# A change to a kernel

A Trainium2 kernel in raw Bass. Each change is traced through the code before it is run; then its result is given, and at the end why.

## The kernel

This version passes the check below. Parts that the changes do not touch are left out, as marked.

~~~python
from contextlib import ExitStack
import numpy as np
import concourse.bass as bass
from concourse import mybir
ALU = mybir.AluOpType
ACT = mybir.ActivationFunctionType
AX = mybir.AxisListType
F32 = mybir.dt.float32
BF16 = mybir.dt.bfloat16
P = 128
C = 128
H = W = 56
S = H * W
T = 2 * W
NT = S // T
GT = 4
NG = NT // GT
# ... lines 18 to 22 left out
HD = C // NH
E = 64
HID = 512
OS = 8
TOPK = 8
class Image:
    def __init__(self, idx, half, par):
        self.idx, self.half, self.par = idx, half, par
    def step(self, n):
        idx, par = self.idx + n, (self.par + n) % 2
        half = self.half + (n - par + self.par) // 2
        return Image(idx, half, par)
def wait(eng, sem, value):
    if isinstance(value, int) and value <= 0:
        return
    eng.wait_ge(sem, value)
# ... lines 39 to 51 stand in the diff
                    x1_d, xh_d, gram):
    sems = []
    with ExitStack() as ctx:
        def sb(name, shape, dt=F32):
            return ctx.enter_context(nc.sbuf_tensor(name, shape, dt))
        def ps(name, shape):
            return ctx.enter_context(nc.psum_tensor(name, shape, F32))
        def sem(name):
            s = nc.alloc_semaphore(name)
            sems.append(s)
            return s
# ... lines 63 to 89 left out
        nhalf = sb("nhalf", [T, GT])
        epst = sb("epst", [T, 2, GT])
        st = sb("st", [T, GT, 6])
        mean = [sb(f"mean{i}", [T, GT]) for i in range(2)]
        var = [sb(f"var{i}", [T, GT]) for i in range(2)]
        tmp = sb("tmp", [T, 2, GT])
        rst = [sb(f"rst{i}", [T, GT]) for i in range(2)]
# ... lines 97 to 105 left out
        pG = pO[:, 0, 264:264 + C + 1]
# ... lines 107 to 113 left out
        st_d = sem("st_d"); mo_d = sem("mo_d"); mo2_d = sem("mo2_d"); ag_d = sem("ag_d"); ep_d = sem("ep_d"); rs_d = sem("rs_d"); xn_d = sem("xn_d")
# ... lines 115 to 123 left out
        g_ps = sem("g_ps"); g_sb = sem("g_sb"); g_z = sem("g_z")
        N_CST = 9
        ORDER = [1, 2, 3, 4, 5, 0, 6]
        PROJ = {0: [0, 1], 1: [2], 2: [3], 3: [4], 4: [5], 5: [6]}
# ... lines 128 to 223 left out
        def _(dve):
# ... lines 225 to 240 left out
            rows = ident[0:T, 0:T].rearrange("p (r w) -> p r w", r=2)
# ... lines 242 to 344 left out
        def _(act):
# ... lines 346 to 358 left out
            def evacuate_qk(g, par):
                act.wait_ge(q_ps, g + 1)
                wait(act, s_ps, g - 1)
                act.activation(QT[par][:, 0:NW * L], pX[:, 0:NW * L], ACT.Identity, bias=qsb[:, 0:1],
                               scale=float(HD) ** -0.5).then_inc(q_sb, 1)
# ... lines 364 to 409 left out
        def _(pe):
# ... lines 411 to 461 left out
            def turn_x(n, k, g):
                pe.wait_ge(xn_d, n.idx * NG + k + 1)
# ... lines 464 to 486 left out
            def body(m, prev, main, nxt):
                n, q = m.step(1), m.step(-1)
                g0 = m.idx * NW
                for wi in range(NW):
# ... lines 491 to 506 left out
                    first = isinstance(m.idx, int) and m.idx == 0
                    older = (main and not (first and wi == 0)) or (prev and wi == 0)
                    if older:
                        done = (m.idx - 1) * NG + (PROJ[min(wi - 1, 5)][-1] + 1 if wi else 0)
                        wait(pe, x1_sb, done)
# ... lines 512 to 516 left out
                    if older:
                        wait(pe, g_sb, (m.idx - 1) * UNITS + sum(s <= wi for s in GRAM))
# ... lines 519 to 541 left out
def scan_phase(nc, B, x1_d, xh_d, gram, w_ffnT, v_ffnT, gamma, beta, w_gates, b_gates, dft, kernA, kernB,
               ident_d, ones_d, x3_d):
    NO = B // OS
    SLOTS = 8
    NX = 3
    K = T // SLOTS
    R = K // 2
    N = B * S
    Q = OS // 2
    HC = C // 2
    with ExitStack() as ctx:
        def sb(name, shape, dt=F32):
            return ctx.enter_context(nc.sbuf_tensor("s_" + name, shape, dt))
        def ps(name, shape):
            return ctx.enter_context(nc.psum_tensor("s_" + name, shape, F32))
        def sem(name):
            return ctx.enter_context(nc.semaphore("s_" + name))
        XT = [sb(f"XT{i}", [C, B, T]) for i in range(2)]
        U = [sb(f"U{i}", [C, T, B]) for i in range(2)]
        XQ = [sb(f"XQ{i}", [T, Q, C]) for i in range(2)]
# ... lines 562 to 575 stand in the diff
        sa = sb("sa", [T, HC])
        sc_ = sb("sc_", [T, HC])
        phalf = sb("phalf", [T, HC])
        nhalf = sb("nhalf", [P, C])
        epst = sb("epst", [T, OS])
        eps8 = sb("eps8", [T, HC])
        D = sb("D", [P, T])
        kern = sb("kern", [P, 4 * HC])
# ... lines 584 to 589 left out
        ident = sb("ident", [P, P])
        st = sb("st", [T, OS, 6])
        mean = sb("mean", [T, OS])
        var = sb("var", [T, OS])
# ... lines 594 to 600 stand in the diff
        pN = ps("pN", [P, 512])
        pG = [ps(f"pG{i}", [P, 512]) for i in range(3)]
        cst = sem("cst"); ini = sem("ini"); dch = sem("dch"); pch = sem("pch"); mmc = sem("mmc")
        b3d = sem("b3d"); bres_d = sem("bres_d"); ready = sem("ready"); splt = sem("splt")
        xq_ld = [sem(f"xq_ld{i}") for i in range(2)]
        x2_ld = [sem(f"x2_ld{i}") for i in range(NX)]
        x3_st = sem("x3_st")
        d_ld = sem("d_ld"); d_ps = sem("d_ps")
# ... lines 609 to 625 stand in the diff
        onesm = XNT[:].rearrange("p a b -> p (a b)")[:, 2 * C:3 * C]
        gam = XNT[:].rearrange("p a b -> p (a b)")[:, 3 * C:4 * C]
        bet = XNT[:].rearrange("p a b -> p (a b)")[:, 4 * C:5 * C]
# ... lines 629 to 644 left out
        def math_octet(j, s, conv, late):
            if s == 0:
                return ((j.idx - 1) * NO - 1, 1, j.par, late and NO == SLOTS)
            return ((j.idx - 1) * NO + s - 1, (s - 1) % 2, (j.par + 1) % 2, conv and s <= NO)
        @block.sync
        def _(sp):
            for dst, src in ((wg[:], w_gates), (ident[:], ident_d), (wt, w_ffnT), (vt, v_ffnT), (onesm, ones_d),
                             (gam, gamma.rearrange("(a c) -> a c", a=1).broadcast_to([P, C])),
# ... lines 653 to 656 left out
            for i, kd in enumerate((kernA, kernB)):
                re, im = kd[0], kd[1]
                o = 2 * HC * i
                sp.dma_start(kern[0:L, o:o + HC], re).then_inc(cst, 16)
                sp.dma_start(kern[0:L, o + HC:o + 2 * HC], im).then_inc(cst, 16)
                sp.dma_start(kern[64:64 + L, o:o + HC], im).then_inc(cst, 16)
                sp.dma_start(kern[64:64 + L, o + HC:o + 2 * HC], re).then_inc(cst, 16)
            sp.wait_ge(splt, 5)
            for i in range(3):
                sp.dma_start(b3[i:i + 1, :], bhi[:, i, :]).then_inc(b3d, 16)
            def tokens(dram, b0, n, c):
                return dram[b0:b0 + n, bass.ds(c * T, T), :].rearrange("b t c -> t b c")
            def load_x1(c, s):
                if s:
                    last = s - NX if s >= NX else max(x for x in range(NO) if x % NX == s % NX) - NO
                    wait(sp, dv, (c.idx * NO + last + 1) * NV)
                sp.dma_start(X2[s % NX][:], tokens(x1_d, OS * s, OS, c.idx)).then_inc(x2_ld[s % NX], 16)
            def body(j, prep, scan, conv, late):
                n, c = j.step(1), j.step(-1)
                for s in range(SLOTS):
                    if prep and s < NO:
                        for a in range(2):
                            o = n.idx * NO + s
                            wait(sp, xt_ps, o * 2 + a - 1)
                            sp.dma_start(XQ[a][:], tokens(xh_d, OS * s + Q * a, Q, n.idx)).then_inc(xq_ld[a], 16)
                    if conv and s + 1 < NO:
                        load_x1(c, s + 1)
                    o, par, cpar, there = math_octet(j, s, conv, late)
                    if there:
                        sp.wait_ge(dv, o * NV + NV)
                    if scan and s == 1:
                        sp.dma_start(D[:], dft[bass.ds(j.idx, 1), :, :].rearrange("a p t -> p (a t)")).then_inc(d_ld, 16)
# ... lines 689 to 695 stand in the diff
            sp.wait_ge(x3_st, NT * NO * 16)
        @block.gpsimd
        def _(pool):
            pool.memset(kern[:], 0.0).then_inc(ini, 1)
            pool.memset(nhalf[:], -0.5)
            pool.memset(epst[:], 1e-6)
            pool.memset(twentieth[:], 0.05)
            pool.memset(eps8[:], 1e-8)
# ... lines 704 to 710 stand in the diff
            pool.wait_ge(b3d, 48)
            def body(j, prep, scan, conv, late):
                c = j.step(-1)
                for s in range(SLOTS):
                    if scan and s == SLOTS - 2:
                        pool.wait_ge(raw_d, j.idx + 1)
                        wait(pool, bx_d, (j.idx - 1) * NO)
                        pb = par_b[j.par]
                        pool.tensor_tensor(pb[:, 0:HC], raw[:, 2 * HC:3 * HC], twentieth[:], ALU.mult)
                        pool.tensor_scalar(pb[:, HC:2 * HC], raw[:, 2 * HC:3 * HC], 0.05, None, ALU.mult)
                        pool.tensor_scalar(pb[:, 2 * HC:3 * HC], raw[:, 3 * HC:4 * HC], -0.05, None, ALU.mult)
                        pool.tensor_scalar(pb[:, 3 * HC:4 * HC], raw[:, 3 * HC:4 * HC], 0.05, None,
                                           ALU.mult).then_inc(pb_d, 1)
                        pool.wait_ge(pr_d, j.idx * 3 + 3)
                        pool.tensor_tensor(sa[:], sa[:], eps8[:], ALU.add).then_inc(pm_d, 1)
                        pool.wait_ge(pm_d, j.idx + 1)
                        pool.tensor_tensor(sa[:], sa[:], phalf[:], ALU.pow).then_inc(mag_d, 1)
# ... lines 728 to 737 stand in the diff
            dve.wait_ge(cst, 16 * 16)
            dve.tensor_scalar(brow[:, 0:C], brow[:, 0:C], 2.0, None, ALU.add).then_inc(splt, 1)
            dve.wait_ge(splt, 1)
            dve.tensor_copy(bhi[:, 0, :], brow).then_inc(splt, 1)
            dve.wait_ge(splt, 2)
            dve.tensor_tensor(bres[:, 0, :], brow, bhi[:, 0, :], ALU.subtract).then_inc(bres_d, 1)
            dve.wait_ge(bres_d, 1)
            dve.tensor_copy(bhi[:, 1, :], bres[:, 0, :]).then_inc(splt, 1)
            dve.wait_ge(splt, 3)
            dve.tensor_tensor(bres[:, 1, :], bres[:, 0, :], bhi[:, 1, :], ALU.subtract).then_inc(splt, 1)
            dve.wait_ge(splt, 4)
            dve.tensor_copy(bhi[:, 2, :], bres[:, 1, :]).then_inc(splt, 1)
            for i in range(2):
                o = 2 * HC * i + HC
                w = dve.tensor_scalar(kern[64:P, o:o + HC], kern[64:P, o:o + HC], -1.0, None, ALU.mult)
            w.then_inc(ready, 1)
            dve.tensor_scalar(mb, gram[:, C:C + 1].broadcast_to([P, C]), 1.0 / N, None, ALU.mult).then_inc(dch, 1)
            dve.wait_ge(mmc, 1)
            dve.scalar_tensor_tensor(ee, pG[0][:, 0:C], 1.0 / N, wt, ALU.mult, ALU.mult).then_inc(dch, 1)
            dve.wait_ge(mmc, 2)
            dve.tensor_copy(fld[0], pG[1][:, 0:C]).then_inc(dch, 1)
# ... lines 759 to 762 left out
            dve.scalar_tensor_tensor(fld[3], pG[2][:, 0:C], 1e-5, fld[1], ALU.add, ALU.subtract).then_inc(dch, 1)
            dve.wait_ge(pch, 2)
# ... lines 765 to 770 left out
            dve.tensor_tensor(fld[0], bet, fld[0], ALU.subtract).then_inc(dch, 1)
# ... lines 772 to 775 left out
            dve.tensor_tensor(fld[0], fld[0], ident[:], ALU.mult).then_inc(dch, 1)
            dve.wait_ge(dch, 12)
            dve.tensor_reduce(zb[:], fld[0], AX.X, ALU.add).then_inc(dch, 1)
# ... lines 779 to 795 stand in the diff
                    if scan and s == SLOTS - 2:
                        dve.wait_ge(d_ps, j.idx + 1)
                        wait(dve, pa_d, j.idx * 8)
                        wait(dve, pb_d, j.idx)
                        dve.tensor_copy(raw[:], pN[0:T, 0:4 * HC]).then_inc(raw_d, 1)
                        dve.wait_ge(raw_d, j.idx + 1)
                        dve.tensor_tensor(sa[:], raw[:, 0:HC], raw[:, 0:HC], ALU.mult).then_inc(pr_d, 1)
                        dve.tensor_tensor(sc_[:], raw[:, HC:2 * HC], raw[:, HC:2 * HC], ALU.mult).then_inc(pr_d, 1)
                        dve.wait_ge(pr_d, j.idx * 3 + 2)
# ... lines 805 to 811 stand in the diff
                    def did(w):
# ... lines 813 to 828 stand in the diff
                        dve.wait_ge(x2_ld[s % NX], (c.idx * len(range(s % NX, NO, NX)) + s // NX + 1) * 16)
                    for a_ in range(2):
                        if conv and s < NO:
                            dve.wait_ge(y_ps, oc * 2 + a_ + 1)
                            v = x2[:, Q * a_:Q * a_ + Q, :]
# ... lines 834 to 844 stand in the diff
                        for i in range(OS):
                            w = dve.bn_stats(st[:, i, :], x2[:, i, :])
# ... lines 847 to 919 stand in the diff
                        pa = par_a[j.par]
                        wait(dve, wp_d, (j.idx - 1) * NO)
                        dve.tensor_scalar(sa[:], sa[:], 1e-8, None, ALU.add).then_inc(pa_d, 1)
                        dve.wait_ge(pa_d, b0 + 1)
                        dve.reciprocal(sa[:], sa[:]).then_inc(pa_d, 1)
                        dve.wait_ge(pa_d, b0 + 2)
                        dve.scalar_tensor_tensor(sa[:], sc_[:], 1.0, sa[:], ALU.add, ALU.mult).then_inc(pa_d, 1)
                        dve.wait_ge(pa_d, b0 + 3)
                        k = 0.95 / 4
                        dve.scalar_tensor_tensor(pa[:, 0:HC], raw[:, 0:HC], k, sa[:], ALU.mult, ALU.mult)
                        dve.scalar_tensor_tensor(pa[:, HC:C], raw[:, 0:HC], k, sa[:], ALU.mult, ALU.mult)
                        dve.scalar_tensor_tensor(pa[:, C:3 * HC], raw[:, HC:C], -k, sa[:], ALU.mult, ALU.mult)
                        dve.scalar_tensor_tensor(pa[:, 3 * HC:4 * HC], raw[:, HC:C], k, sa[:], ALU.mult,
                                                 ALU.mult).then_inc(pa_d, 1)
                        dve.wait_ge(pa_d, b0 + 4)
# ... lines 935 to 941 stand in the diff
        def _(act):
# ... lines 943 to 950 stand in the diff
                    o, par, cpar, there = math_octet(j, s, conv, late)
                    oc = c.idx * NO + s
                    conv_s = conv and s < NO
                    def needs(k):
                        act.wait_ge(dv, o * NV + k)
                    for k in range(K):
                        if scan:
                            t = K * s + k
                            if t == 0:
                                wait(act, y_ps, c.idx * NO * 2)
                            act.wait_ge(z_ps, j.idx * T + t + 1)
                            act.activation(U[j.par][:, t, :], pW[t // R % 2][:, B * (t % R):B * (t % R) + B], ACT.Tanh,
                                           bias=zb[:, 0:1], scale=0.5).then_inc(u_sb, 1)
                        if prep and s < NO and k in (2, 4):
                            a = k // 2 - 1
                            act.wait_ge(xt_ps, (n.idx * NO + s) * 2 + a + 1)
# ... lines 967 to 1015 stand in the diff
        def _(pe):
            pe.wait_ge(cst, 16 * 16)
            pe.wait_ge(b3d, 48)
            pe.wait_ge(dch, 1)
            pe.matmul(pG[0][:, 0:C], gram[:, 0:C], wt, start=True, stop=True).then_inc(mmc, 1)
            pe.matmul(pG[1][:, 0:C], mb, wt, start=True, stop=True).then_inc(mmc, 1)
            pe.wait_ge(dch, 2)
            pe.matmul(pG[2][:, 0:C], onesm, ee, start=True, stop=True).then_inc(mmc, 1)
# ... lines 1024 to 1026 left out
            pe.wait_ge(pch, 1)
            pe.wait_ge(dch, 14)
            def inputs(j, r):
                if r == 0:
                    pe.wait_ge(xt_sb, (j.idx + 1) * NO * 2)
# ... lines 1032 to 1034 left out
            def turn_u(c, s, a):
                wait(pe, x2_d, (c.idx * NO + s) * 2 + a)
                for i in range(Q):
                    w = pe.transpose(pY[0:T, C * i:C * i + C], U[c.par][:, :, OS * s + Q * a + i], ident[:])
                w.then_inc(y_ps, 1)
            def body(j, prep, scan, conv, late):
# ... lines 1041 to 1043 left out
                for s in range(SLOTS):
                    oc = c.idx * NO + s
                    conv_s = conv and s < NO
                    for k in range(K):
# ... lines 1048 to 1055 left out
                        if scan and s == SLOTS - 2 and k == 0:
                            pe.wait_ge(d_ld, j.idx * 16 + 16)
                            if conv_s:
                                pe.wait_ge(n_sb, oc * 2)
                            pe.matmul(pN[0:T, 0:4 * HC], D[:], kern[:], start=True, stop=True).then_inc(d_ps, 1)
# ... lines 1061 to 1063 left out
                        if conv_s and k == 1:
                            turn_u(c, s, 1)
                        if conv and s + 1 < NO and k == K - 2:
                            turn_u(c, s + 1, 0)
                        if prep and s < NO and k in (1, 3):
                            a = k // 2
                            o = n.idx * NO + s
                            pe.wait_ge(xq_ld[a], o * 16 + 16)
                            wait(pe, xt_sb, o * 2 + a)
                            if conv:
                                wait(pe, n_sb, oc * 2)
                            for i in range(Q):
# ... lines 1076 to 1088 stand in the diff
                        if conv_s and k >= K - OS:
                            for i in (k - (K - OS),):
                                if i % Q == 0:
                                    pe.wait_ge(n_sb, oc * 2 + i // Q + 1)
                                wait(pe, g_sb, oc * OS + max(i - 2, 0))
                                pe.matmul(pG[i % 3][0:T, 0:3 * C], XNT[:, i, :], wg[:], start=True, stop=False,
                                          skip_group_check=True)
                                pe.matmul(pG[i % 3][0:T, 0:3 * C], ones3[:], b3[:], start=False, stop=True,
                                          skip_group_check=True).then_inc(g_ps, 1)
            chunks(body, pe)
def expert_phase(nc, B, x3_d, gate_wT, gate_b, w1, b1, w2, ident_d, ones_d, wm_d, po_d, ox_d, out):
    NP = B // 2
    G = GT * T
    with ExitStack() as ctx:
        def sb(name, shape, dt=F32):
            return ctx.enter_context(nc.sbuf_tensor("e_" + name, shape, dt))
        def ps(name, shape):
            return ctx.enter_context(nc.psum_tensor("e_" + name, shape, F32))
        def sem(name):
            return ctx.enter_context(nc.semaphore("e_" + name))
        def pairs(body, eng):
# ... lines 1110 to 1121 left out
        with ExitStack() as rt:
            def sb(name, shape, dt=F32):
                return rt.enter_context(nc.sbuf_tensor("r_" + name, shape, dt))
            def ps(name, shape):
                return rt.enter_context(nc.psum_tensor("r_" + name, shape, F32))
            def sem(name):
                return rt.enter_context(nc.semaphore("r_" + name))
# ... lines 1129 to 1140 left out
            st = sb("st", [T, NT, 6])
            mean = [sb(f"mean{o}", [T, NT]) for o in range(2)]
            var = [sb(f"var{o}", [T, NT]) for o in range(2)]
            tmp = sb("tmp", [T, NT])
            rst = [sb(f"rst{o}", [T, NT]) for o in range(2)]
            nhalf = sb("nhalf", [T, NT])
# ... lines 1147 to 1153 left out
            st_d = sem("st_d"); mo_d = sem("mo_d"); ag_d = sem("ag_d"); ep_d = sem("ep_d"); rs_d = sem("rs_d"); xn_d = sem("xn_d")
# ... lines 1155 to 1186 left out
            def _(pool):
                pool.memset(epst[:], 1e-5)
                pool.memset(nhalf[:], -0.5).then_inc(ini, 1)
                pool.wait_ge(ini, 1)
                def body(m, one, two):
                    if one:
                        for o in range(2):
                            b = m.idx * 2 + o
                            pool.wait_ge(ag_d, b + 1)
# ... lines 1196 to 1258 left out
            def _(act):
                act.wait_ge(cst, 80)
                def body(m, one, two):
# ... lines 1262 to 1271 left out
                    if one:
                        for k in range(NG):
# ... lines 1274 to 1280 left out
                            act.activation(Lg[m.par][:, G * k:G * k + G], pL[k % 2][:, 0:G], ACT.Identity,
                                           bias=gb[:, 0:1]).then_inc(l_sb, 1)
# ... lines 1283 to 1321 left out
        with ExitStack() as ex:
            def sb(name, shape, dt=F32):
                return ex.enter_context(nc.sbuf_tensor("x_" + name, shape, dt))
            def ps(name, shape):
                return ex.enter_context(nc.psum_tensor("x_" + name, shape, F32))
            def sem(name):
                return ex.enter_context(nc.semaphore("x_" + name))
            PO = sb("PO", [C, B, E])
            W1 = [sb(f"W1{p}", [C, HID]) for p in range(2)]
            W2 = [sb(f"W2{p}", [P, NH4, C]) for p in range(2)]
# ... lines 1332 to 1388 left out
            def _(act):
                def body(m, one, two):
                    if one:
                        act.wait_ge(h_ps, m.idx + 1)
                        wait(act, z_ps, m.idx - 1)
                        for k in range(NH4):
                            w = act.activation(Hs[m.par][:, k, :], pH[m.par][:, B * k:B * k + B], ACT.Gelu,
                                               bias=B1[m.par][:, k:k + 1])
# ... lines 1397 to 1418 left out
            def sb(name, shape, dt=F32):
                return sc.enter_context(nc.sbuf_tensor("c_" + name, shape, dt))
            def ps(name, shape):
                return sc.enter_context(nc.psum_tensor("c_" + name, shape, F32))
            def sem(name):
                return sc.enter_context(nc.semaphore("c_" + name))
# ... lines 1425 to 1518 left out
def kernel(**inputs):
# ... lines 1520 to 1541 left out
    B = g["x"].shape[0]
# ... lines 1543 to 1554 left out
~~~

## The check

Each version is built for the chip and then run in the instruction-level simulator with its race detector on. The run must end, and the outputs must be finite and agree with the reference within bounds. A version can fail by a data race, a semaphore race, a deadlock, NaN or inf, wrong values, a read of memory that it has not written, or a refusal by the build. The simulator fills memory that was never written with NaN and refuses most reads of bytes that still belong to an earlier tile. The race detector takes semaphore waits and drains, with what follows from them, as order. Queue order serves between TensorE's matmuls and transposes, except in the row-tile case below; on another engine it does not order a compute instruction's write after an earlier compute instruction's read, whatever the distance. It also counts as data races, when nothing orders them, two engines on one PSUM bank and 32-partition quadrant, reads included; two matmuls from different row tiles of one tiling mode into one bank and quadrant; and two Pool instructions in which different Q7 cores both read or both write the same 16 partitions, the cores being counted from each operand's start partition. A wait on an engine's compute instruction covers its earlier compute instructions. Most reads of SBUF or PSUM bytes last written under another tensor's name are refused, padding included.

## Change 1, to the kernel above

~~~diff
--- before.py
+++ after.py
@@ -39,13 +39,13 @@
 def tokens_of(dram, b):
     return dram[bass.ds(b, 1)].rearrange("a (n r) w c -> (a r w) n c", r=2)
 PIECES = 1
-def moments(dve, halves, mean, var, tmp, sem, base, done):
+def moments(dve, halves, mean, var, tmp, sem, base, done, sign=0.5):
     dve.tensor_tensor(mean, halves[:, :, 1], halves[:, :, 4], ALU.add)
     dve.tensor_tensor(tmp, halves[:, :, 1], halves[:, :, 4], ALU.subtract)
     dve.tensor_tensor(var, halves[:, :, 2], halves[:, :, 5], ALU.add).then_inc(sem, 1)
     dve.wait_ge(sem, base + 1)
     dve.scalar_tensor_tensor(tmp, tmp, 0.25, tmp, ALU.mult, ALU.mult)
-    dve.tensor_scalar(mean, mean, 0.5, None, ALU.mult).then_inc(sem, 1)
+    dve.tensor_scalar(mean, mean, sign, None, ALU.mult).then_inc(sem, 1)
     dve.wait_ge(sem, base + 2)
     dve.scalar_tensor_tensor(var, var, 1.0 / C, tmp, ALU.mult, ALU.add).then_inc(done, 1)
 def attention_phase(nc, B, x, w_qkvT, qkv_bias, w_projT, proj_bias, rel_table, mask, ident_d, ones_d,
@@ -562,14 +562,15 @@
         X2 = [sb(f"X2{i}", [T, OS, C]) for i in range(NX)]
         XN = sb("XN", [T, OS, C])
         XNT = sb("XNT", [C, OS, T])
-        TG = [sb(f"TG{i}", [T, OS, 2 * C]) for i in range(2)]
-        Z = sb("Z", [T, OS, C])
-        Dl = sb("Dl", [T, OS, C])
-        BX = sb("BX", [T, OS, C])
-        W2 = sb("W2", [T, OS, C])
-        Wv = sb("Wv", [T, OS, C])
-        IN = sb("IN", [T, OS, C])
-        half = {n: sb(n, [T, OS, HC]) for n in ("t0", "d0", "t1", "d1", "t2", "d2", "q0", "q1", "q2")}
+        TG = [sb(f"TG{i}", [T, 4, OS, HC]) for i in range(2)]
+        Z = sb("Z", [T, 2, OS, HC])
+        Dl = sb("Dl", [T, 2, OS, HC])
+        BX = sb("BX", [T, 2, OS, HC])
+        W2 = sb("W2", [T, 2, OS, HC])
+        Wv = sb("Wv", [T, 2, OS, HC])
+        IN = sb("IN", [T, 2, OS, HC])
+        half = {n: sb(n, [T, OS, HC]) for n in ("d0", "t1", "d1", "t2", "d2")}
+        pairs = {n: sb(n, [T, 2, OS, HC]) for n in ("f0", "f1")}
         par_a = [sb(f"par_a{i}", [T, 5 * HC]) for i in range(2)]
         par_b = [sb(f"par_b{i}", [T, 4 * HC]) for i in range(2)]
         raw = sb("raw", [T, 4 * HC])
@@ -594,7 +595,8 @@
         tmp = sb("tmp", [T, OS])
         twentieth = sb("twentieth", [T, HC])
         rst = sb("rst", [T, OS])
-        cols = sb("cols", [P, 2])
+        nmr = sb("nmr", [T, OS])
+        cols = sb("cols", [P, 3])
         pW = [ps(f"pW{i}", [C, 512]) for i in range(2)]
         pX = ps("pX", [P, 512])
         pY = ps("pY", [P, 512])
@@ -609,17 +611,17 @@
         xt_ps = sem("xt_ps"); xt_sb = sem("xt_sb")
         w_ps = sem("w_ps"); z_ps = sem("z_ps"); u_sb = sem("u_sb")
         y_ps = sem("y_ps"); x2_d = sem("x2_d"); st_d = sem("st_d"); mo_d = sem("mo_d"); ag_d = sem("ag_d"); ep_d = sem("ep_d")
-        rs_d = sem("rs_d"); xn_d = sem("xn_d"); n_ps = sem("n_ps"); n_sb = sem("n_sb")
+        rs_d = sem("rs_d"); pw_d = sem("pw_d"); xn_d = sem("xn_d"); n_ps = sem("n_ps"); n_sb = sem("n_sb")
         g_ps = sem("g_ps"); g_sb = sem("g_sb"); sp_d = sem("sp_d")
         raw_d = sem("raw_d"); pr_d = sem("pr_d"); mag_d = sem("mag_d"); th_d = sem("th_d"); pa_d = sem("pa_d")
         pb_d = sem("pb_d"); pm_d = sem("pm_d")
         bp = sem("bp"); bx_d = sem("bx_d"); wp_d = sem("wp_d"); wv_d = sem("wv_d")
         dv = sem("dv"); am = sem("am")
-        NV = 28
-        NA = 8
-        brow = Z[0:1, :, :].rearrange("p a b -> p (a b)")[:, 0:3 * C]
-        bres = Wv[0:1, :, :].rearrange("p a b -> p (a b)")[:, 0:6 * C].rearrange("p (a b) -> p a b", a=2)
-        bhi = W2[0:1, :, :].rearrange("p a b -> p (a b)")[:, 0:9 * HC].bitcast(BF16).rearrange("p (a b) -> p a b", a=3)
+        NV = 24
+        NA = 7
+        brow = Z[0:1].rearrange("p a b c -> p (a b c)")[:, 0:3 * C]
+        bres = Wv[0:1].rearrange("p a b c -> p (a b c)")[:, 0:6 * C].rearrange("p (a b) -> p a b", a=2)
+        bhi = W2[0:1].rearrange("p a b c -> p (a b c)")[:, 0:9 * HC].bitcast(BF16).rearrange("p (a b) -> p a b", a=3)
         block = ctx.enter_context(nc.Block())
         wt = XNT[:].rearrange("p a b -> p (a b)")[:, 0:C]
         vt = XNT[:].rearrange("p a b -> p (a b)")[:, C:2 * C]
@@ -689,7 +691,7 @@
                     if there:
                         t_, b_ = (c.idx * T - T, OS * (NO - 1)) if s == 0 else (c.idx * T, OS * (s - 1))
                         sp.dma_start(x3_d[b_:b_ + OS, bass.ds(t_, T), :].rearrange("b t c -> t b c"),
-                                     Wv[:]).then_inc(x3_st, 16)
+                                     IN[:].rearrange("t r b c -> t (r b c)").rearrange("t (b c) -> t b c", b=OS)).then_inc(x3_st, 16)
                     if scan and s == SLOTS - 1:
                         load_x1(j, 0)
             chunks(body, sp)
@@ -704,7 +706,8 @@
             pool.memset(phalf[:], 0.5)
             pool.memset(ones3[:], 1.0)
             pool.memset(cols[:, 0:1], 1.0)
-            pool.memset(cols[:, 1:2], 0.5).then_inc(pch, 1)
+            pool.memset(cols[:, 1:2], 0.5)
+            pool.memset(cols[:, 2:3], -0.5).then_inc(pch, 1)
             pool.wait_ge(pch, 1)
             pool.wait_ge(dch, 5)
             pool.tensor_tensor(fld[4], fld[3], nhalf[:, 0:C], ALU.pow).then_inc(pch, 1)
@@ -728,10 +731,12 @@
                     if conv and s < NO:
                         o = c.idx * NO + s
                         pool.wait_ge(ag_d, o + 1)
-                        wait(pool, xn_d, o)
+                        wait(pool, xn_d, o * 2)
                         pool.tensor_tensor(rst[:], var[:], epst[:, 0:OS], ALU.add).then_inc(ep_d, 1)
                         pool.wait_ge(ep_d, o + 1)
-                        pool.tensor_tensor(rst[:], rst[:], nhalf[0:T, 0:OS], ALU.pow).then_inc(rs_d, 1)
+                        pool.tensor_tensor(rst[:], rst[:], nhalf[0:T, 0:OS], ALU.pow).then_inc(pw_d, 1)
+                        pool.wait_ge(pw_d, o + 1)
+                        pool.tensor_tensor(nmr[:], mean[:], rst[:], ALU.mult).then_inc(rs_d, 1)
             chunks(body, pool)
         @block.vector
         def _(dve):
@@ -779,17 +784,18 @@
             dve.wait_ge(dch, 13)
             dve.tensor_scalar(zb[:], zb[:], 0.5, None, ALU.mult).then_inc(dch, 1)
             dve.memset(U[1][:, T - 1, :], -1.0).then_inc(ready, 1)
-            t0, d0, t1, d1, t2, d2, q0, q1, q2, c1, c2 = (half[n][:] for n in (
-                "t0", "d0", "t1", "d1", "t2", "d2", "q0", "q1", "q2", "q2", "t2"))
+            d0, t1, d1, t2, d2 = (half[n][:] for n in ("d0", "t1", "d1", "t2", "d2"))
+            f0, f1 = pairs["f0"][:], pairs["f1"][:]
+            t0 = f0[:, 1]
             def turned_by(out, of, coef, part_sem, sem_, n):
-                dve.tensor_tensor(out[:], of[:], coef[:, 0:C].unsqueeze(1).broadcast_to([T, OS, C]), ALU.mult)
-                for r in range(2):
-                    w = dve.tensor_tensor(W2[:, :, HC * r:HC * r + HC], of[:, :, HC * (1 - r):HC * (1 - r) + HC],
-                                          coef[:, C + HC * r:C + HC * r + HC].unsqueeze(1).broadcast_to([T, OS, HC]),
-                                          ALU.mult)
-                w.then_inc(part_sem, 1)
+                def by(first):
+                    return coef[:, first:first + C].rearrange("t (r c) -> t r c", r=2).unsqueeze(2).broadcast_to([T, 2, OS, HC])
+                dve.tensor_tensor(out[:], of, by(0), ALU.mult)
+                dve.tensor_tensor(W2[:], of[:, ::-1], by(C), ALU.mult).then_inc(part_sem, 1)
                 dve.wait_ge(part_sem, n + 1)
-                dve.tensor_tensor(out[:], out[:], W2[:], ALU.add).then_inc(sem_, 1)
+                dve.tensor_tensor(flat(out), flat(out), flat(W2), ALU.add).then_inc(sem_, 1)
+            def flat(v):
+                return v[:].rearrange("t r b c -> t (r b c)")
             def body(j, prep, scan, conv, late):
                 c = j.step(-1)
                 for s in range(SLOTS):
@@ -805,7 +811,7 @@
                         dve.tensor_tensor(sa[:], sa[:], sc_[:], ALU.add).then_inc(pr_d, 1)
                     o, par, cpar, there = math_octet(j, s, conv, late)
                     tg = TG[par]
-                    tfr, tfi, tf, ti = tg[:, :, 0:HC], tg[:, :, HC:C], tg[:, :, 0:C], tg[:, :, C:2 * C]
+                    tfr, tfi, tf, ti = tg[:, 0], tg[:, 1], tg[:, 0:2], tg[:, 2:4]
                     a = par_a[cpar]
                     ar = a[:, 0:HC].unsqueeze(1).broadcast_to([T, OS, HC])
                     a2 = a[:, 4 * HC:5 * HC].unsqueeze(1).broadcast_to([T, OS, HC])
@@ -813,16 +819,14 @@
                         w.then_inc(dv, 1)
                     def after(n, o=o):
                         dve.wait_ge(dv, o * NV + n)
+                    def both(v):
+                        return v.rearrange("t b c -> t (b c)").unsqueeze(1).broadcast_to([T, 2, OS * HC])
+                    def rows(v):
+                        return v.rearrange("t r b c -> t r (b c)")
                     if there:
                         dve.wait_ge(g_sb, o * OS + OS)
                         wait(dve, dv, o * NV)
                         wait(dve, am, o * NA)
-                        did(dve.tensor_tensor(t0, tfr, tfi, ALU.add))
-                        did(dve.scalar_tensor_tensor(d0, tfi, 1.0, a2, ALU.add, ALU.mult))
-                        after(1)
-                        did(dve.scalar_tensor_tensor(t0, t0, 2.0, ar, ALU.add, ALU.mult))
-                        after(2)
-                        did(dve.scalar_tensor_tensor(d0, tfr, 1.0, d0, ALU.add, ALU.mult))
                     if conv and s < NO:
                         oc = c.idx * NO + s
                         x2 = X2[s % NX]
@@ -834,11 +838,8 @@
                             dve.scalar_tensor_tensor(v, pY[0:T, :].rearrange("t (b c) -> t b c", b=Q), 0.5, v,
                                                      ALU.mult, ALU.add).then_inc(x2_d, 1)
                         if there and a_ == 0:
-                            dve.wait_ge(sp_d, o * 3 + 3)
-                            did(dve.scalar_tensor_tensor(Dl[:], Z[:], 0.0, Dl[:], ALU.max, ALU.add))
-                        if there and a_ == 1:
-                            after(5)
-                            did(dve.scalar_tensor_tensor(Dl[:], ti, 1.0, Dl[:], ALU.add, ALU.mult))
+                            did(dve.tensor_tensor(t0, tfr, tfi, ALU.add))
+                            did(dve.scalar_tensor_tensor(d0, tfi, 1.0, a2, ALU.add, ALU.mult))
                     if conv and s < NO:
                         dve.wait_ge(x2_d, oc * 2 + 2)
                         wait(dve, ag_d, oc)
@@ -847,73 +848,61 @@
                         w.then_inc(st_d, 1)
                         dve.wait_ge(st_d, oc + 1)
                         wait(dve, rs_d, oc)
-                        wait(dve, xn_d, oc)
-                        moments(dve, st, mean[:], var[:], tmp[:], mo_d, oc * 2, ag_d)
+                        moments(dve, st, mean[:], var[:], tmp[:], mo_d, oc * 2, ag_d, -0.5)
                     if there:
+                        after(1)
+                        did(dve.scalar_tensor_tensor(t0, t0, 2.0, ar, ALU.add, ALU.mult))
+                        after(2)
+                        did(dve.scalar_tensor_tensor(d0, tfr, 1.0, d0, ALU.add, ALU.mult))
+                        dve.wait_ge(sp_d, o * 2 + 2)
+                        did(dve.scalar_tensor_tensor(flat(Dl), flat(Dl), 88.0, flat(Z), ALU.min, ALU.max))
+                        after(5)
+                        did(dve.scalar_tensor_tensor(flat(Dl), ti.rearrange("t r b c -> t (r b c)"), 1.0, flat(Dl), ALU.add, ALU.mult))
                         after(6)
                         dve.wait_ge(bx_d, o + 1)
                         wait(dve, wv_d, o)
-                        did(dve.tensor_tensor(IN[:], Dl[:], BX[:], ALU.mult))
+                        wait(dve, x3_st, o * 16)
+                        did(dve.tensor_tensor(flat(IN), flat(Dl), flat(BX), ALU.mult))
+                        after(7)
+                        turned_by(Wv, IN[:], a, wp_d, wv_d, o)
                         dve.wait_ge(am, o * NA + 3)
-                        did(dve.scalar_tensor_tensor(t1, d0, -2.0, t1, ALU.mult, ALU.add))
-                        after(7)
-                        wait(dve, x3_st, o * 16)
-                        turned_by(Wv, IN, a, wp_d, wv_d, o)
+                        did(dve.scalar_tensor_tensor(t1, d0, -2.0, t1, ALU.mult, ALU.subtract))
                     if conv and s < NO:
-                        dve.wait_ge(rs_d, oc + 1)
-                        wait(dve, bx_d, oc)
-                        wait(dve, n_ps, oc * 2)
-                        for i in range(OS):
-                            w = dve.tensor_scalar(XN[:, i, :], x2[:, i, :], mean[:, i:i + 1], rst[:, i:i + 1],
-                                                  ALU.subtract, ALU.mult)
-                        w.then_inc(xn_d, 1)
-                        dve.wait_ge(xn_d, oc + 1)
+                        dve.wait_ge(xn_d, oc * 2 + 2)
                         if s == 0:
                             dve.wait_ge(pb_d, c.idx + 1)
-                        turned_by(BX, XN, par_b[c.par], bp, bx_d, oc)
+                        turned_by(BX, XN[:].rearrange("t b (r c) -> t r b c", r=2), par_b[c.par], bp, bx_d, oc)
                     if there:
                         dve.wait_ge(am, o * NA + 6)
-                        did(dve.scalar_tensor_tensor(t2, d1, -2.0, t2, ALU.mult, ALU.add))
-                    if there:
-                        did(dve.scalar_tensor_tensor(q1, q1, -0.25, d1, ALU.add, ALU.subtract))
-                        did(dve.scalar_tensor_tensor(d1, t1, 1.0, d1, ALU.add, ALU.mult))
-                        after(9)
+                        did(dve.scalar_tensor_tensor(t2, d1, 2.0, t2, ALU.mult, ALU.subtract))
+                        did(dve.scalar_tensor_tensor(f1[:, 0], f1[:, 0], -0.25, d1, ALU.add, ALU.subtract))
+                        did(dve.scalar_tensor_tensor(f1[:, 1], t1, -1.0, d1, ALU.add, ALU.mult))
+                        did(dve.scalar_tensor_tensor(f0[:, 0], f0[:, 0], -0.25, d0, ALU.add, ALU.add))
+                        did(dve.scalar_tensor_tensor(t0, t0, 1.0, d0, ALU.add, ALU.mult))
                         dve.wait_ge(am, o * NA + 7)
-                        did(dve.scalar_tensor_tensor(c2, t2, 1.0, d2, ALU.add, ALU.mult))
-                        did(dve.scalar_tensor_tensor(c1, q2, -0.25, d2, ALU.add, ALU.subtract))
-                    if there:
-                        after(13)
-                        did(dve.scalar_tensor_tensor(q1, c1, 1.0, q1, ALU.add, ALU.mult))
-                        after(13)
-                        did(dve.scalar_tensor_tensor(d1, c1, 1.0, d1, ALU.add, ALU.mult))
+                        did(dve.scalar_tensor_tensor(t1, t1, -0.25, d2, ALU.add, ALU.subtract))
+                        did(dve.scalar_tensor_tensor(t2, t2, -1.0, d2, ALU.add, ALU.mult))
                         after(14)
-                        did(dve.scalar_tensor_tensor(q1, q1, 1.0, c2, ALU.add, ALU.subtract))
+                        did(dve.scalar_tensor_tensor(rows(f1), both(t1), 1.0, rows(f1), ALU.add, ALU.mult))
                         after(16)
-                        did(dve.tensor_tensor(c2, c2, d1, ALU.add))
-                        did(dve.scalar_tensor_tensor(q0, q0, -0.25, d0, ALU.add, ALU.subtract))
-                        did(dve.scalar_tensor_tensor(d0, t0, 1.0, d0, ALU.add, ALU.mult))
+                        did(dve.tensor_tensor(rows(f1), rows(f1), both(t2), ALU.add))
+                        after(17)
+                        did(dve.scalar_tensor_tensor(rows(f0), both(f1[:, 0]), 1.0, rows(f0), ALU.add, ALU.mult))
+                        dve.wait_ge(wv_d, o + 1)
+                        did(dve.scalar_tensor_tensor(flat(Wv), tf.rearrange("t r b c -> t (r b c)"), 1.0, flat(Wv), ALU.add, ALU.mult))
                         after(18)
-                        did(dve.tensor_tensor(q0, q1, q0, ALU.mult))
-                        after(19)
-                        did(dve.tensor_tensor(d0, q1, d0, ALU.mult))
+                        did(dve.tensor_tensor(rows(f0), rows(f0), both(f1[:, 1]), ALU.add))
                         after(20)
-                        did(dve.scalar_tensor_tensor(q0, q0, 1.0, c2, ALU.add, ALU.subtract))
+                        did(dve.scalar_tensor_tensor(rows(Wv[:]), both(f0[:, 0]), 1.0, rows(Wv[:]), ALU.add,
+                                                     ALU.mult))
+                        did(dve.scalar_tensor_tensor(rows(IN[:]), both(f0[:, 1]), 1.0, rows(IN[:]), ALU.add,
+                                                     ALU.mult))
                         after(22)
-                        did(dve.tensor_tensor(c2, c2, d0, ALU.add))
-                        dve.wait_ge(wv_d, o + 1)
-                        did(dve.scalar_tensor_tensor(Wv[:], tf, 1.0, Wv[:], ALU.add, ALU.mult))
-                        after(24)
-                        def both(v):
-                            return v.unsqueeze(2).broadcast_to([T, OS, 2, HC])
-                        def split(v):
-                            return v.rearrange("t b (r c) -> t b r c", r=2)
-                        did(dve.tensor_tensor(split(Wv[:]), split(Wv[:]), both(q0), ALU.mult))
-                        dve.wait_ge(am, o * NA + 8)
-                        did(dve.tensor_tensor(split(IN[:]), split(IN[:]), both(t1), ALU.mult))
-                        after(26)
-                        did(dve.tensor_tensor(Wv[:], Wv[:], IN[:], ALU.add))
-                        after(27)
-                        did(dve.scalar_tensor_tensor(Wv[:], X2[((s or NO) - 1) % NX][:], 0.5, Wv[:], ALU.add, ALU.add))
+                        did(dve.scalar_tensor_tensor(flat(Wv), flat(Wv), 0.5, flat(IN), ALU.add, ALU.add))
+                        after(23)
+                        did(dve.tensor_tensor(flat(IN).rearrange("t (b r c) -> t b r c", b=OS, r=2),
+                                              X2[((s or NO) - 1) % NX][:].rearrange("t b (r c) -> t b r c", r=2),
+                                              Wv[:].rearrange("t r b c -> t b r c"), ALU.add))
                     if scan and s == SLOTS - 2:
                         dve.wait_ge(th_d, j.idx + 1)
                         b0 = j.idx * 8
@@ -935,7 +924,7 @@
                         dve.tensor_tensor(sa[:], pa[:, 0:HC], pa[:, 0:HC], ALU.mult).then_inc(pa_d, 1)
                         dve.tensor_tensor(sc_[:], pa[:, 3 * HC:4 * HC], pa[:, 3 * HC:4 * HC], ALU.mult).then_inc(pa_d, 1)
                         dve.wait_ge(pa_d, b0 + 6)
-                        dve.tensor_tensor(pa[:, 4 * HC:5 * HC], sa[:], sc_[:], ALU.add).then_inc(pa_d, 2)
+                        dve.scalar_tensor_tensor(pa[:, 4 * HC:5 * HC], sa[:], -1.0, sc_[:], ALU.mult, ALU.subtract).then_inc(pa_d, 2)
                         dve.wait_ge(pa_d, b0 + 8)
             chunks(body, dve)
         @block.scalar
@@ -943,8 +932,9 @@
             act.wait_ge(ready, 2)
             act.wait_ge(dch, 14)
             act.wait_ge(pch, 1)
-            t0, d0, t1, d1, t2, d2, q0, q1, q2, c1, c2 = (half[n][:] for n in (
-                "t0", "d0", "t1", "d1", "t2", "d2", "q0", "q1", "q2", "q2", "t2"))
+            d0, t1, d1, t2, d2 = (half[n][:] for n in ("d0", "t1", "d1", "t2", "d2"))
+            f0, f1 = pairs["f0"][:], pairs["f1"][:]
+            t0 = f0[:, 1]
             def body(j, prep, scan, conv, late):
                 n, c = j.step(1), j.step(-1)
                 for s in range(SLOTS):
@@ -967,49 +957,52 @@
                             wait(act, w_ps, j.idx * (T // R))
                             act.copy(XT[n.par][:, OS * s + Q * a:OS * s + Q * a + Q, :].rearrange("c b t -> c (b t)"),
                                      pX[:, 0:Q * T]).then_inc(xt_sb, 1)
-                        if there and k == 1:
-                            needs(3)
+                        if conv_s and k in (4, 5):
+                            if k == 4:
+                                act.wait_ge(rs_d, oc + 1)
+                                wait(act, bx_d, oc)
+                                wait(act, n_ps, oc * 2)
+                            for i in range(Q * (k - 4), Q * (k - 3)):
+                                w = act.activation(XN[:, i, :], X2[s % NX][:, i, :], ACT.Identity, bias=nmr[:, i:i + 1],
+                                                   scale=rst[:, i:i + 1])
+                            w.then_inc(xn_d, 1)
+                        if there and k == 3:
+                            needs(4)
                             act.activation(t1, t0, ACT.Square).then_inc(am, 1)
-                            act.activation(q0, t0, ACT.Square, bias=cols[0:T, 1:2]).then_inc(am, 1)
-                        if there and k == 1:
-                            needs(4)
+                            act.activation(f0[:, 0], t0, ACT.Square, bias=cols[0:T, 1:2]).then_inc(am, 1)
+                        if there and k == 4:
                             act.activation(d1, d0, ACT.Square).then_inc(am, 1)
-                        if there and k == 2:
+                        if there and k == 6:
                             act.wait_ge(am, o * NA + 3)
                             act.activation(d2, d1, ACT.Square).then_inc(am, 1)
                         if scan and s == SLOTS - 2 and k == 3:
                             act.wait_ge(mag_d, j.idx + 1)
                             act.activation(sc_[:], sa[:], ACT.Tanh, scale=0.5).then_inc(th_d, 1)
-                        if there and k == 5:
-                            needs(8)
-                            act.activation(q1, t1, ACT.Square, bias=cols[0:T, 1:2]).then_inc(am, 1)
-                            act.activation(t2, t1, ACT.Square).then_inc(am, 1)
                         if conv_s and k == 5:
                             for a, bank in enumerate((pN, pX)):
                                 act.wait_ge(n_ps, oc * 2 + a + 1)
                                 wait(act, g_ps, oc * OS)
                                 act.copy(XNT[:, Q * a:Q * a + Q, :].rearrange("c b t -> c (b t)"),
                                          bank[:, 0:Q * T]).then_inc(n_sb, 1)
-                        if there and k == 6:
-                            needs(9)
-                            act.activation(q2, t2, ACT.Square, bias=cols[0:T, 1:2]).then_inc(am, 1)
-                        if there and k == K - 1:
-                            needs(23)
-                            act.activation(t1, c2, ACT.Identity, bias=cols[0:T, 0:1], scale=-1.0).then_inc(am, 1)
+                        if there and k == 7:
+                            needs(8)
+                            act.activation(f1[:, 0], t1, ACT.Square, bias=cols[0:T, 2:3]).then_inc(am, 1)
+                            act.activation(t2, t1, ACT.Square).then_inc(am, 1)
+                        if there and k == 9:
+                            needs(11)
+                            act.activation(t1, t2, ACT.Square, bias=cols[0:T, 2:3]).then_inc(am, 1)
                         if conv_s and k > K - OS:
                             for i in range(k - (K - OS) - 1, OS if k == K - 1 else k - (K - OS)):
                                 act.wait_ge(g_ps, oc * OS + i + 1)
                                 if i == 0:
                                     wait(act, dv, (oc - 1) * NV)
                                     wait(act, dv, (oc - 1) * NV + 7)
-                                act.activation(TG[s % 2][:, i, :], pG[i % 3][0:T, 0:2 * C], ACT.Tanh, scale=0.5)
-                                act.copy(Z[:, i, :], pG[i % 3][0:T, 2 * C:3 * C]).then_inc(g_sb, 1)
+                                act.activation(TG[s % 2][:, :, i, :], pG[i % 3][0:T, 0:2 * C].rearrange("t (r c) -> t r c", r=4), ACT.Tanh, scale=0.5)
+                                act.copy(Z[:, :, i, :], pG[i % 3][0:T, 2 * C:3 * C].rearrange("t (r c) -> t r c", r=2)).then_inc(g_sb, 1)
                     if conv_s:
                         act.wait_ge(g_sb, oc * OS + OS)
-                        act.activation(Dl[:], Z[:], ACT.Abs).then_inc(sp_d, 1)
-                        act.wait_ge(sp_d, oc * 3 + 1)
-                        act.activation(Dl[:], Dl[:], ACT.Exp, scale=-1.0).then_inc(sp_d, 1)
-                        act.wait_ge(sp_d, oc * 3 + 2)
+                        act.activation(Dl[:], Z[:], ACT.Exp).then_inc(sp_d, 1)
+                        act.wait_ge(sp_d, oc * 2 + 1)
                         act.activation(Dl[:], Dl[:], ACT.Ln, bias=cols[0:T, 0:1]).then_inc(sp_d, 1)
             chunks(body, act)
         @block.tensor
@@ -1076,13 +1069,13 @@
                                 w = pe.transpose(pX[:, T * i:T * i + T], XQ[a][:, i, :], ident[0:T, 0:T])
                             w.then_inc(xt_ps, 1)
                         if conv_s and k == 5:
-                            pe.wait_ge(xn_d, oc + 1)
                             if scan and s == SLOTS - 2:
                                 pe.wait_ge(raw_d, j.idx + 1)
                             if prep:
                                 pe.wait_ge(xt_sb, (n.idx * NO + s) * 2 + 2)
                             wait(pe, n_sb, oc * 2)
                             for a, bank in enumerate((pN, pX)):
+                                pe.wait_ge(xn_d, oc * 2 + a + 1)
                                 for i in range(Q):
                                     w = pe.transpose(bank[:, T * i:T * i + T], XN[:, Q * a + i, :], ident[0:T, 0:T])
                                 w.then_inc(n_ps, 1)
~~~

### Trace

1. Hunks in order.
- `moments` gains `sign`; it scales `mean`.
- SBUF: TG becomes `[T,4,OS,HC]`; Z, Dl, BX, W2, Wv, IN become `[T,2,OS,HC]`; four half tiles give way to pairs f0, f1; `nmr` is new; `cols` has 3 columns.
- Semaphore `pw_d` is new; NV 28 to 24, NA 8 to 7; brow, bres, bhi are re-viewed.
- SP stores IN instead of Wv.
- Pool: a third `cols` memset; xn_d wait doubled; `nmr` computed; rs_d moved onto it.
- DVE: `turned_by` uses two multiplies; the octet math is reordered; the XN block is removed; a2 is negated.
- ACT: writes XN at k 4 and 5; new squares; softplus takes two sp_d steps.
- PE: waits xn_d per half.

2. Counts. dv: t0, d0 (1, 2); t0, d0 (3, 4); Dl, Dl (5, 6); IN 7; t1 8; t2 9; f1 halves 10, 11; f0 half 12; t0 13; t1 14; t2 15; f1 16, 17; f0 18; Wv 19; f0 20; Wv 21; IN 22; Wv 23; IN 24. NV = 24 agrees. am: t1, f0[0], d1, d2, f1[0], t2, t1 make 7 = NA. sp_d: two per octet, and `dve.wait_ge(sp_d, o * 2 + 2)` agrees. xn_d: two per octet in Pool, DVE and PE.

3. Normalization values. `mean` is now minus the mean, `nmr` is minus mean times rstd, and ACT computes `rst*x + nmr`. That is the old XN. nmr is written by Pool after `pool.wait_ge(pw_d, o + 1)` and read by ACT after `act.wait_ge(rs_d, oc + 1)`. Reuse of rst and nmr: `wait(pool, xn_d, o * 2)` covers both ACT halves of the previous octet. Reuse of mean: `wait(dve, rs_d, oc)` covers Pool's read. These hold.

4. Signs. With a2 negative, d0 is the negative of the old d0, and `t1 = -2*d0 - t1` equals minus the old t1. Its square with bias -0.5 equals the old square with +0.5. `(t1 - 1)*d1` is the negated product, so adding replaces subtracting later. Softplus: `min(log(1+exp z), 88)` maxed with z is sound for ordinary z. The values look consistent.

5. Squares across ACT and DVE. Can did 11 read t1 before did 8 lands? `dve.wait_ge(am, o * NA + 6)` is met only after ACT passed `needs(8)`; closed. Can ACT overwrite t1 while did 11 reads it? `needs(11)` closes that. Can did 14 overtake? It waits am 7, whose activation followed `needs(11)`.

6. Progress. ACT at k = 3 needs dv 4, which DVE reaches after `moments`; that needs y_ps for both halves, the second from PE at k = 1, while ACT at k = 0 and 1 waits only for the scan. rs_d for k = 4 follows from ag_d. At k = 5 ACT writes the second XN half before waiting for n_ps, so PE's `xn_d` waits can be met. needs(8) at k = 7 rests on wv_d work that uses BX of the step before. No cycle shows in printed lines.

7. The removed XN block on DVE carried `w.then_inc(xn_d, 1)` and `dve.wait_ge(xn_d, oc + 1)`. That was a DVE wait on a DVE instruction, which covers every earlier DVE instruction. What did it order? Just before it stands `turned_by(Wv, ...)`, ending in `tensor_tensor(out, out, W2, ADD).then_inc(sem_, 1)`, which reads W2. Just after it stands `turned_by(BX, ...)`, whose second multiply writes W2. So the old wait put the read of W2 before the rewrite.

8. The new path, a step with both `there` and `conv and s < NO`, such as s = 1 of the first conv chunk when NO > 1 (o = 0, oc = 1):
- multiply into Wv, multiply into W2, wait on wp_d 1;
- add Wv + W2, wv_d becomes 1;
- `dve.wait_ge(am, o * NA + 3)`, then did 8 on t1 and d0;
- `dve.wait_ge(xn_d, oc * 2 + 2)`;
- multiply XN into BX;
- multiply into W2.
The wait on `wv_d, o + 1` comes only before did 19, after this. Does any wait in between cover the add?

9. am 3 is ACT's Square of d0, issued after `needs(4)`; dv 4 precedes the add. xn_d 4 is ACT's second XN half at k = 5, behind rs_d (Pool, from ag_d of `moments`, also before the add), bx_d 1 and n_ps 2, both of the earlier octet. ACT's own program order before k = 5 contains only `needs(4)`; `needs(8)` comes at k = 7. The pb_d wait exists only at s = 0 and is Pool's. The inner `dve.wait_ge(bp, oc + 1)` comes after the W2 multiply. So nothing reaches past dv 4 toward the add, and neither did 8 nor the BX multiply is waited on.

10. Does the DVE queue itself order it? By the stated check, queue order on an engine other than TensorE does not order a write after an earlier read, whatever the distance. The Trainium skill's VectorE page likewise says the pipeline DRAIN between operations is not a data-visibility fence. So the W2 read by the Wv add and the W2 write for BX are unordered on the same bytes.

11. Is the step reached? NO = B // OS, and B's line is left out; `late and NO == SLOTS` and `load_x1(c, s + 1)` show a kernel written for several octets, so conv with s = 1 occurs. It recurs in later octets.

12. Remaining places. BX's overwrite after did 7's read is closed by `after(7)`. In the opposite direction, W2 rewritten for Wv after the BX add's read is closed by `dve.wait_ge(bx_d, o + 1)`. IN rewritten at did 22 is covered by the wv_d wait. The IN store is covered by `wait(dve, x3_st, o * 16)`. TG, Z and Dl are protected by dv waits of `(oc-1)*NV` and `+7`; did 5 and did 7 are the last readers of Z and Dl.

13. Build. `of[:, ::-1]` steps backwards in a free dimension of a four-dimensional operand; partitions stay in dim 0. Space scarcely changes: nine half tiles become five plus two double ones, plus nmr and one column. No refusal is evident.

14. Weighing: values, counts and progress hold, but the removal of DVE's self-wait leaves the W2 rewrite unordered with the preceding read on every schedule that has both octets. The forecast is a data race on W2, first at the first step holding both a math octet and a convolution octet.

Verdict before the run: it fails with a data race (chance of passing: 9 in 100).

### Result

The version failed with a data race.

~~~text
RaceCondition: Single-core race (core 0)
WRITE(s_W2) without proper synchronization with prior op READ(s_W2) which is DVE instruction #17071, but this WRITE is only synchronized with DVE instructions through #17070.
Prior Instruction I-14781 : DVE TensorTensor wait:S[s_wp_d]>=1 out=[dt.float32@s_Wv_set:[[1024, 112], [1, 1024]]] in=[dt.float32@s_Wv_set:[[1024, 112], [1, 1024]], dt.float32@s_W2_set:[[1024, 112], [1, 1024]]] op=AluOpType.add  update:S[s_wv_d]++1
Current Instruction I-14786 : DVE TensorTensor out=[dt.float32@s_W2_set:[[1024, 112], [1, 1024]]] in=[dt.float32@s_XN_set+64:[[1024, 112], [-64, 2], [128, 8], [1, 64]], dt.float32@s_par_b0_set+128:[[256, 112], [64, 2], [0, 8], [1, 64]]] op=AluOpType.mult  update:S[s_bp]++1
~~~

## Trying a fix

Steps 7 to 10 found this fault. I-14781 is the closing add of `turned_by(Wv, ...)`, the W2 read #17071; I-14786 is the second multiply of `turned_by(BX, ...)`, synchronized only through #17070. The repair must put that add before the BX call, here by a wait on its `wv_d`.

~~~diff
--- before.py
+++ after.py
@@ -870,4 +870,6 @@
                     if conv and s < NO:
                         dve.wait_ge(xn_d, oc * 2 + 2)
+                        if there:
+                            dve.wait_ge(wv_d, o + 1)
                         if s == 0:
                             dve.wait_ge(pb_d, c.idx + 1)
~~~

The add raises `wv_d` to `o + 1`, so the new wait puts its read of W2 before the rewrite for BX. The opposite direction already has `bx_d, o + 1`. The wait rests only on an earlier DVE add whose own needs are met, so it adds no cycle and changes no count. Rechecking the squares, IN, XN and `nmr` shows no second race; left-out lines and numerical agreement remain the risk. Chance of passing: 84 in 100.

The patched version passed the check.

The run confirms that `dve.wait_ge(wv_d, o + 1)` removes the reported race and that no other fault shows in the check; the patched version was not run on a chip. The wait is on the very add that reads W2, so the patch cures the fault. It gives up any overlap of that add with the BX call, whose first multiply does not touch W2. The wait need only come before the call's second multiply, which writes W2; that it must come before the whole call, as the try says, is too strict. The rest of the change stays, and the printed lines show no other place to mend.

## Why change 1 failed

The deciding rule is the check's: DVE queue order does not order a write after an earlier read, whatever the distance. In the passing kernel DVE itself raised `xn_d` after the add for Wv, so its own `dve.wait_ge(xn_d, oc + 1)` covered that read of W2.

On a chip, likely only the checker objects: the VectorE queue is strict FIFO, and two DVE operations stand between; one intervening operation removed even the measured stale read-after-write. No measurement of write-after-read is at hand; not run.

The trace in hindsight. Steps 7 to 10 decided it, and they hold. Two details are false. In step 6, ACT at k = 0 does not wait only for the scan's `z_ps`: where t is 0 it also runs `wait(act, y_ps, c.idx * NO * 2)`, which asks only for transposes of earlier chunks and so adds no cycle. In step 11, B's line is not left out, since `B = g["x"].shape[0]` is printed; what is not printed is the shape of x. The recounts agree: 24 dv, 7 am, 2 sp_d, 2 xn_d per octet. Step 11 rested on the unprinted size of B; the message settles it, because o = 0 beside a convolution octet requires s = 1 and NO above 1. The message also settles step 13's doubt over `of[:, ::-1]`: the operand was built with step -64. The patched version passed, so steps 3 to 6 and 12 raise no open fault under the check. The trace named no second fault.

To carry over. When work moves from one engine to another, list what its old same-engine semaphore wait ordered incidentally, especially reads of a scratch buffer such as W2 that the next helper call rewrites.
